# Phase 2 gate and node-logit evacuation from PSUM: work division between Scalar and Vector engines, with the matching buffers and semaphores

A Trainium2 kernel in raw Bass, reviewed for correctness before it was run.

## The reference

~~~python
import numpy as np
import jax
import jax.numpy as jnp
def _softmax(x, axis=-1):
    return jax.nn.softmax(x, axis=axis)
def _gelu(x):
    return jax.nn.gelu(x, approximate=True)
def _silu(x):
    return jax.nn.silu(x)
def _sigmoid(x):
    return jax.nn.sigmoid(x)
def _layernorm(x, axis=-1, eps=1e-05):
    m = jnp.mean(x, axis=axis, keepdims=True)
    v = jnp.var(x, axis=axis, keepdims=True)
    return (x - m) / jnp.sqrt(v + eps)
def _scatter_add(tgt, idx, src, axis=0):
    return tgt.at[idx].add(src)
def _segment_sum(src, seg, n):
    return jax.ops.segment_sum(src, seg, n)
kernel_name = 'mk_vit_tower_cls_d1_tok_img768_r4_6610c6'
def setup_inputs(seed: int=0):
    np.random.seed(seed)
    _w = jnp.asarray
    def _rec_inputs():
        import jax
        import jax.numpy as jnp
        _rk = jax.random.key(seed)
        x = 7.57192e-06 + 1.00007 * jax.random.normal(jax.random.fold_in(_rk, 1), (128, 224, 224, 3), jnp.float32)
        cls_tok = 0.02 * jax.random.normal(jax.random.fold_in(_rk, 5), (1, 1, 192), jnp.float32)
        return (x, cls_tok)
    x, cls_tok = _rec_inputs()
    def _L0_tok_setup():
        import jax, jax.numpy as jnp
        import numpy as np
        PATCH = 16
        DIM = 192
        EPS = 0.001
        def _shifts(x):
            zw = jnp.zeros_like(x[:, :, :1, :])
            right = jnp.concatenate([zw, x[:, :, :-1, :]], axis=2)
            left = jnp.concatenate([x[:, :, 1:, :], zw], axis=2)
            zh = jnp.zeros_like(x[:, :1, :, :])
            down = jnp.concatenate([zh, x[:, :-1, :, :]], axis=1)
            up = jnp.concatenate([x[:, 1:, :, :], zh], axis=1)
            return [right, left, down, up]
        def _patchify(x, p):
            b, H, W, C = x.shape
            hh, ww = (H // p, W // p)
            x = x.reshape(b, hh, p, ww, p, C)
            x = x.transpose(0, 1, 3, 2, 4, 5)
            return x.reshape(b, hh * ww, p * p * C)
        key = jax.random.key(seed)
        k1, k2 = jax.random.split(key)
        b, H, Wd, C = (64, 224, 224, 3)
        F = PATCH * PATCH * 5 * C
        x = jax.random.normal(k1, (b, H, Wd, C), dtype=jnp.float32)
        gamma = jnp.ones((F,), dtype=jnp.float32)
        beta = jnp.zeros((F,), dtype=jnp.float32)
        W = jax.random.normal(k2, (F, DIM), dtype=jnp.float32)
        bb = jnp.zeros((DIM,), dtype=jnp.float32)
        return {'x': x, 'gamma': gamma, 'beta': beta, 'W': W, 'b': bb}
    _L0_tok_all = _L0_tok_setup()
    _L0_tok_in = {k: v for k, v in _L0_tok_all.items() if k in ('gamma', 'beta', 'W', 'b')}
    del _L0_tok_all
    def _L0_attn_setup():
        import jax, jax.numpy as jnp
        import numpy as np
        def depthwise_conv1d(x, w, pad):
            return jax.lax.conv_general_dilated(x, w, window_strides=(1,), padding=[(pad, pad)], dimension_numbers=('NCH', 'OIH', 'NCH'), feature_group_count=x.shape[1])
        key = jax.random.key(seed)
        ks = jax.random.split(key, 6)
        B, L, D, F = (2, 512, 192, 64)
        return {'x': jax.random.normal(ks[0], (B, L, D), jnp.float32), 'w_in': jax.random.normal(ks[1], (D, 4 * D), jnp.float32) * D ** (-0.5), 'b_in': jnp.zeros((4 * D,), jnp.float32), 'w_filt': jax.random.normal(ks[2], (F, D), jnp.float32) * F ** (-0.5), 'b_filt': jnp.zeros((D,), jnp.float32), 'w_short': jax.random.normal(ks[3], (D, 1, 3), jnp.float32) * 0.5, 'b_short': jnp.zeros((D,), jnp.float32), 'w_out': jax.random.normal(ks[4], (D, D), jnp.float32) * D ** (-0.5), 'b_out': jnp.zeros((D,), jnp.float32)}
    _L0_attn_all = _L0_attn_setup()
    _L0_attn_in = {k: v for k, v in _L0_attn_all.items() if k in ('w_in', 'b_in', 'w_filt', 'b_filt', 'w_short', 'b_short', 'w_out', 'b_out')}
    del _L0_attn_all
    def _L0_ffn_setup():
        import jax, jax.numpy as jnp
        import numpy as np
        DEPTH = 11
        def _fff_forward(inputs, weights_in, weights_out, depth=DEPTH):
            B, S, _ = inputs.shape
            n_nodes = weights_in.shape[0]
            max_index = n_nodes - 1
            all_logits = jnp.einsum('bsd,nd->bsn', inputs, weights_in)
            def step(prev_idx, _):
                sel = jnp.clip(prev_idx, 0, max_index)
                logits = jnp.take_along_axis(all_logits, sel[..., None], axis=-1)[..., 0]
                new_idx = jnp.clip(2 * sel + 1 + (logits > 0).astype(sel.dtype), 0, max_index)
                return (new_idx, (logits, new_idx))
            idx0 = jnp.zeros((B, S), dtype=jnp.int32)
            _, (logits_seq, idx_seq) = jax.lax.scan(step, idx0, None, length=depth - 1)
            logits = jnp.concatenate([jnp.zeros((1, B, S), all_logits.dtype), logits_seq], axis=0)
            node_idx = jnp.concatenate([idx0[None], idx_seq], axis=0)
            act = jax.nn.gelu(logits, approximate=False)
            onehot = jax.nn.one_hot(node_idx, n_nodes, dtype=act.dtype)
            coeff = jnp.einsum('dbs,dbsn->bsn', act, onehot)
            return jnp.einsum('bsn,nd->bsd', coeff, weights_out)
        key = jax.random.key(seed)
        k1, k2, k3 = jax.random.split(key, 3)
        B, S, D = (4, 1024, 192)
        n_nodes = 2 * DEPTH - 1
        return {'inputs': jax.random.normal(k1, (B, S, D), dtype=jnp.float32), 'weights_in': jax.random.normal(k2, (n_nodes, D), dtype=jnp.float32), 'weights_out': jax.random.normal(k3, (n_nodes, D), dtype=jnp.float32)}
    _L0_ffn_all = _L0_ffn_setup()
    _L0_ffn_in = {k: v for k, v in _L0_ffn_all.items() if k in ('weights_in', 'weights_out')}
    del _L0_ffn_all
    return {'x': x, 'cls_tok': cls_tok, 'L0_tok_gamma': _L0_tok_in['gamma'], 'L0_tok_beta': _L0_tok_in['beta'], 'L0_tok_W': _L0_tok_in['W'], 'L0_tok_b': _L0_tok_in['b'], 'L0_attn_w_in': _L0_attn_in['w_in'], 'L0_attn_b_in': _L0_attn_in['b_in'], 'L0_attn_w_filt': _L0_attn_in['w_filt'], 'L0_attn_b_filt': _L0_attn_in['b_filt'], 'L0_attn_w_short': _L0_attn_in['w_short'], 'L0_attn_b_short': _L0_attn_in['b_short'], 'L0_attn_w_out': _L0_attn_in['w_out'], 'L0_attn_b_out': _L0_attn_in['b_out'], 'L0_ffn_weights_in': _L0_ffn_in['weights_in'], 'L0_ffn_weights_out': _L0_ffn_in['weights_out']}
def reference(x, cls_tok, L0_tok_gamma, L0_tok_beta, L0_tok_W, L0_tok_b, L0_attn_w_in, L0_attn_b_in, L0_attn_w_filt, L0_attn_b_filt, L0_attn_w_short, L0_attn_b_short, L0_attn_w_out, L0_attn_b_out, L0_ffn_weights_in, L0_ffn_weights_out):
    import jax
    import jax.numpy as jnp
    def _L0_tok_ref(x, gamma, beta, W, b):
        import jax, jax.numpy as jnp
        import numpy as np
        PATCH = 16
        DIM = 192
        EPS = 0.001
        def _shifts(x):
            zw = jnp.zeros_like(x[:, :, :1, :])
            right = jnp.concatenate([zw, x[:, :, :-1, :]], axis=2)
            left = jnp.concatenate([x[:, :, 1:, :], zw], axis=2)
            zh = jnp.zeros_like(x[:, :1, :, :])
            down = jnp.concatenate([zh, x[:, :-1, :, :]], axis=1)
            up = jnp.concatenate([x[:, 1:, :, :], zh], axis=1)
            return [right, left, down, up]
        def _patchify(x, p):
            b, H, W, C = x.shape
            hh, ww = (H // p, W // p)
            x = x.reshape(b, hh, p, ww, p, C)
            x = x.transpose(0, 1, 3, 2, 4, 5)
            return x.reshape(b, hh * ww, p * p * C)
        x5 = jnp.concatenate([x] + _shifts(x), axis=-1)
        tokens = _patchify(x5, PATCH)
        mu = jnp.mean(tokens, axis=-1, keepdims=True)
        var = jnp.mean(jnp.square(tokens - mu), axis=-1, keepdims=True)
        ln = (tokens - mu) * jax.lax.rsqrt(var + EPS) * gamma + beta
        return jnp.einsum('bnf,fd->bnd', ln, W) + b
    def _L0_attn_ref(x, w_in, b_in, w_filt, b_filt, w_short, b_short, w_out, b_out):
        import jax, jax.numpy as jnp
        import numpy as np
        def depthwise_conv1d(x, w, pad):
            return jax.lax.conv_general_dilated(x, w, window_strides=(1,), padding=[(pad, pad)], dimension_numbers=('NCH', 'OIH', 'NCH'), feature_group_count=x.shape[1])
        B, L, D = x.shape
        F = w_filt.shape[0]
        x_short = depthwise_conv1d(x.transpose(0, 2, 1), w_short, 1).transpose(0, 2, 1) + b_short
        proj = x @ w_in + b_in
        x_proj, z_proj, v1, v2 = jnp.split(proj, 4, axis=-1)
        z = jax.nn.silu(z_proj)
        t = jnp.arange(L, dtype=jnp.float32)[:, None]
        f = jnp.arange(F, dtype=jnp.float32)[None, :]
        pos_basis = jnp.sin(t * f / F)
        filt = (pos_basis @ w_filt + b_filt).T
        conv = depthwise_conv1d(x_proj.transpose(0, 2, 1), filt[:, None, :], L // 2)[:, :, :L]
        y = conv.transpose(0, 2, 1) * v1 * v2 * z
        return (y + x_short) @ w_out + b_out
    def _L0_ffn_ref(inputs, weights_in, weights_out):
        import jax, jax.numpy as jnp
        import numpy as np
        DEPTH = 11
        def _fff_forward(inputs, weights_in, weights_out, depth=DEPTH):
            B, S, _ = inputs.shape
            n_nodes = weights_in.shape[0]
            max_index = n_nodes - 1
            all_logits = jnp.einsum('bsd,nd->bsn', inputs, weights_in)
            def step(prev_idx, _):
                sel = jnp.clip(prev_idx, 0, max_index)
                logits = jnp.take_along_axis(all_logits, sel[..., None], axis=-1)[..., 0]
                new_idx = jnp.clip(2 * sel + 1 + (logits > 0).astype(sel.dtype), 0, max_index)
                return (new_idx, (logits, new_idx))
            idx0 = jnp.zeros((B, S), dtype=jnp.int32)
            _, (logits_seq, idx_seq) = jax.lax.scan(step, idx0, None, length=depth - 1)
            logits = jnp.concatenate([jnp.zeros((1, B, S), all_logits.dtype), logits_seq], axis=0)
            node_idx = jnp.concatenate([idx0[None], idx_seq], axis=0)
            act = jax.nn.gelu(logits, approximate=False)
            onehot = jax.nn.one_hot(node_idx, n_nodes, dtype=act.dtype)
            coeff = jnp.einsum('dbs,dbsn->bsn', act, onehot)
            return jnp.einsum('bsn,nd->bsd', coeff, weights_out)
        return _fff_forward(inputs, weights_in, weights_out)
    h = _L0_tok_ref(x, L0_tok_gamma, L0_tok_beta, L0_tok_W, L0_tok_b)
    h = jnp.concatenate([jnp.broadcast_to(cls_tok, (h.shape[0], 1, h.shape[2])), h], axis=1)
    h = h + _L0_attn_ref(_layernorm(h, axis=-1), L0_attn_w_in, L0_attn_b_in, L0_attn_w_filt, L0_attn_b_filt, L0_attn_w_short, L0_attn_b_short, L0_attn_w_out, L0_attn_b_out)
    h = h + _L0_ffn_ref(_layernorm(h, axis=-1), L0_ffn_weights_in, L0_ffn_weights_out)
    return h
_drawn_inputs = setup_inputs
def setup_inputs(seed=0):
    import zlib
    import numpy as np
    out = dict(_drawn_inputs(seed))
    spreads = {'L0_tok_gamma': (1.0, 0.2),
     'L0_tok_beta': (0.0, 0.1),
     'L0_tok_b': (0.0, 2.0),
     'L0_attn_b_in': (0.0, 0.1),
     'L0_attn_b_filt': (0.0, 0.1),
     'L0_attn_b_short': (0.0, 0.8),
     'L0_attn_b_out': (0.0, 2.0)}
    factors = {}
    for name, (base, spread) in spreads.items():
        noise = np.random.default_rng([zlib.crc32(name.encode()), seed]).standard_normal(out[name].shape)
        drawn = base * np.exp(spread * noise) if base else spread * noise
        out[name] = jnp.asarray(drawn.astype(out[name].dtype))
    for name, factor in factors.items():
        out[name] = (out[name] * factor).astype(out[name].dtype)
    return out
~~~

## The kernel before

This version failed with a data race:

~~~text
PsumBankConflict: PSUM bank conflict (core 0): Activation READ(psum) and the earlier DVE READ(psum) both use PSUM bank 4, partitions 0-31, and nothing orders them: the earlier instruction is DVE instruction #1187 and engine Activation is only synchronized with DVE instructions through #1171. Two engines may not access one 2048-byte PSUM bank within the same 32-partition quadrant at the same time, reads included and whether or not their bytes overlap (here partitions 0-127 on DVE and 0-127 on Activation): the bank is one single-ported RAM per partition and the hardware does not arbitrate. On trn2 the NEFF runs to completion and NRT reports TRAINIUM_NC_ERROR_TYPE_PSUM_COLLISION (NRT_EXEC_COMPLETED_WITH_ERR, code 1004), a colliding read can return corrupted data and a colliding Activation or DVE write is mostly dropped; measured for every pairing of a PE write, an Activation read or write and a DVE read or write in one block, clean across quadrants and across banks. Order the two with a semaphore wait, or put them on different banks. (neuron-cc's scheduler fences such pairs, in a pass concourse does not run; Tile serializes the accesses to each PSUM bank.)
Prior Instruction I-3521 : DVE TensorTensor wait:S[zv_in_psum]>=2 out=[dt.float32@gate0_124_set:[[896, 128], [224, 2], [1, 192]]] in=[dt.float32@psum_set+2048:[[4096, 128], [224, 2], [1, 192]], dt.float32@szv0_122_set:[[384, 128], [1, 384]]] op=AluOpType.mult  update:S[gate_ready]++1
[cut]
~~~

Parts that the change does not touch are left out, as marked.

~~~python
import numpy as np
import concourse.bass as bass
from concourse import mybir
F32 = mybir.dt.float32
F32R = mybir.dt.float32r
ALU = mybir.AluOpType
ACT = mybir.ActivationFunctionType
AXIS = mybir.AxisListType
NIMG, IMG, CH, PATCH, DIM = 128, 224, 3, 16, 192
GRID = IMG // PATCH
NTOK = GRID * GRID + 1
QUAD = 4
NBATCH = -(-NTOK // QUAD)
PTOK = NBATCH * QUAD
HALF = DIM // 2
ROWF = IMG * CH
LEAD, PITCH = 4, 680
BAND = PATCH + 2
PXF = PATCH * CH
NFEAT = PATCH * PATCH * 5 * CH
NSHIFT = 5
RINGF = PXF + 2 * CH
PATF = BAND * RINGF
NCHUNK = 8
COPY_POOL = (3, 8, 13)
PATCH_SLOT = [2 if w in COPY_POOL else (w - sum(v < w for v in COPY_POOL)) % 2 for w in range(GRID)]
WCOL = DIM + 2
KROW = NFEAT // 128
HCOL = DIM + 3
SPAD = NTOK // 2
# ... lines 31 to 33 left out
HANK = TAP0 + NTOK
GPADW = 424
CG = 8
NGROUP = DIM // CG
FFREQ = 64
NODES, NODEX = 21, 32
DIMN = DIM + NODEX
INNER = 15
TOK_EPS, LN_EPS = 1e-3, 1e-5
PIXEL_OF = ((0, 0), (0, -1), (0, 1), (-1, 0), (1, 0))
COPY_GAP = 1200
COPY_AT = [s * COPY_GAP + 111 - (di + 1) * RINGF - (dj + 1) * CH for s, (di, dj) in enumerate(PIXEL_OF)]
# ... lines 46 to 57 left out
def build(nc, x, cls_tok, gamma, beta, W, tok_b, w_in, b_in, w_filt, b_filt, w_short, b_short,
          w_out, b_out, wn_in, wn_out, c_basis, c_count, out):
    def dram(name, shape):
        return nc.dram_tensor(name, shape, F32, kind="Internal").ap()
# ... lines 62 to 126 left out
    nodes = pr2.take("nodes", [NODEX, DIM])
    node_m = pr2.take("node_mean", [NODEX, 1])
    cls_h = pr2.take("cls_h", [128, HCOL])
    cls6 = pr2.take("cls6", [128, 6])
    cls_v = pr2.take("cls_v", [128, 1])
    r2 = Region(big)
    win = r2.take("win", [HALF + 1, 2, 3 * DIM + DIMN])
    win_hi = r2.take("win_hi", [HALF + 1, 2, 3 * DIM + DIMN], F32R)
    win_lo = r2.take("win_lo", [HALF + 1, 2, 3 * DIM + DIMN], F32R)
    hin = [r2.take(f"hin{s}", [128, QUAD, HCOL]) for s in range(2)]
    xn = [r2.take(f"xn{s}", [128, QUAD, DIM]) for s in range(2)]
    xnT = [r2.take(f"xnT{s}", [HALF, 2, QUAD + 2, 128]) for s in range(2)]
    xn_hi = [r2.take(f"xn_hi{s}", [HALF + 1, 2, QUAD * 128], F32R) for s in range(2)]
    xn_lo = [r2.take(f"xn_lo{s}", [HALF + 1, 2, QUAD * 128], F32R) for s in range(2)]
    silu = [r2.take(f"silu{p}", [128, 2, DIM]) for p in range(2)]
    szv = [r2.take(f"szv{p}", [128, 2, DIM]) for p in range(2)]
    gate = [r2.take(f"gate{s}", [128, QUAD, DIMN]) for s in range(2)]
    short = [r2.take(f"short{s}", [HALF, 2, QUAD * 128]) for s in range(2)]
    proj = [r2.take(f"proj{s}", [HALF, 2, QUAD, 128]) for s in range(2)]
    woT = zeros[0:HALF, 0:2 * (DIM + 1)].rearrange("p (h k) -> p h k", h=2)
    r3 = Region(big)
    Y = r3.take("Y", [128, PTOK, DIM])
    after_y = r3.at
    src0 = [r3.take(f"src0_{s}", [TAP0, CG, 128]) for s in range(2)]
    src1 = [r3.take(f"src1_{s}", [TAP1L, CG, 128]) for s in range(2)]
    toep = [r3.take(f"toep{s}", [TAP0, CG, HANK]) for s in range(2)]
    r4 = Region(after_y)
    gy = [r4.take(f"gy{s}", [128, QUAD, DIMN]) for s in range(2)]
    lgh = [r4.take(f"lgh{s}", [128, QUAD, NODEX]) for s in range(2)]
    sh = [r4.take(f"sh{s}", [HALF, 2, QUAD * 128]) for s in range(2)]
    hb = [r4.take(f"hb{s}", [128, QUAD, HCOL]) for s in range(2)]
# ... lines 158 to 171 left out
    coefT = r4.take("coefT", [128, 128])
    assert max(r1.at, r2.at, r3.at, r4.at) <= nc.sbuf_usable_end, (r1.at, r2.at, r3.at, r4.at)
    assert pr.at <= big + 8 * BAND * PITCH and pr2.at <= prep_end, (pr.at, pr2.at, prep_end)
    ps = nc.alloc_psum_tensor("psum", [128, 8, 512], F32)
    S = nc.alloc_semaphore
    BIAS_STEP = 13
# ... lines 178 to 185 left out
    band_loaded = [S(f"band_loaded{s}") for s in range(2)]
    ring_zeroed = S("ring_zeroed")
    patch_dve, patch_pool = S("patch_dve"), S("patch_pool")
    xT_in_psum, xT_hi_ready, xT_lo_ready = S("xT_in_psum"), S("xT_hi_ready"), S("xT_lo_ready")
    tok_in_psum, tok_copied = S("tok_in_psum"), S("tok_copied")
    core_squared, edge_squared, edges_summed = S("core_squared"), S("edge_squared"), S("edges_summed")
    tvar_ready, trstd_ready, h_ready, hstat_ready = S("tvar_ready"), S("trstd_ready"), S("h_ready"), S("hstat_ready")
    h_stored = [S(f"h_stored{s}") for s in range(2)]
    h_made, bn_made = S("h_made"), S("bn_made")
    dve_step = S("dve_step")
    pool_step = S("pool_step")
    win_loaded, win_split, win_his, win_nodes = S("win_loaded"), S("win_split"), S("win_his"), S("win_nodes")
    hin_loaded = [S(f"hin_loaded{s}") for s in range(2)]
    xn_ready, xnT_in_psum, xnT_ready, xn_hi_ready, xn_lo_ready = (
        S("xn_ready"), S("xnT_in_psum"), S("xnT_ready"), S("xn_hi_ready"), S("xn_lo_ready"))
    halo_ready, centre_ready, short_ready = S("halo_ready"), S("centre_ready"), S("short_ready")
    zv_in_psum, silu_ready, gate_ready = S("zv_in_psum"), S("silu_ready"), S("gate_ready")
    proj_in_psum, proj_ready, node_kept = S("proj_in_psum"), S("proj_ready"), S("node_kept")
    gate_stored = [S(f"gate_stored{s}") for s in range(2)]
    short_stored = [S(f"short_stored{s}") for s in range(2)]
    proj_stored = [S(f"proj_stored{s}") for s in range(2)]
    taps_loaded = [S(f"taps_loaded{s}") for s in range(2)]
    conv_in_psum, conv_kept_act, conv_kept_dve, y_padded = (
        S("conv_in_psum"), S("conv_kept_act"), S("conv_kept_dve"), S("y_padded"))
    gy_loaded = [S(f"gy_loaded{s}") for s in range(2)]
    hb_loaded = [S(f"hb_loaded{s}") for s in range(2)]
    wo_turned, wo_copied, wo_nodes = S("wo_turned"), S("wo_copied"), S("wo_nodes")
    y_ready, yT_in_psum, u_ready, mix_in_psum, h2_ready = (
        S("y_ready"), S("yT_in_psum"), S("u_ready"), S("mix_in_psum"), S("h2_ready"))
    var_ready, rstd_ready = S("var_ready"), S("rstd_ready")
    lgh_ready, logit_ready = S("lgh_ready"), S("logit_ready")
    gel_ready, coef_ready, coefT_in_psum, coefT_ready = (
        S("gel_ready"), S("coef_ready"), S("coefT_in_psum"), S("coefT_ready"))
    node_in_psum, out_ready, tree_set = S("node_in_psum"), S("out_ready"), S("tree_set")
    out_stored = [S(f"out_stored{s}") for s in range(2)]
    def wait(eng, sem, value):
        if not isinstance(value, int) or value > 0:
            eng.wait_ge(sem, value)
    def hold(eng, sem, value):
        if not isinstance(value, int) or value > 0:
            eng.wait_ge(sem, value)
# ... lines 227 to 256 left out
    def lay_out(eng, n, s, ww):
        slot = PATCH_SLOT[ww]
        back = next(d for d in range(1, GRID + 1) if PATCH_SLOT[(ww - d) % GRID] == slot)
        if not isinstance(n, int) or n >= back:
            hold(eng, xT_in_psum, n - back + 1) if eng is nc.gpsimd else eng.wait_ge(xT_in_psum, n - back + 1)
        at = LEAD - CH + PXF * ww
        return eng.tensor_copy(patch[slot][:, 0:PATF].rearrange("p (r f) -> p r f", f=RINGF),
# ... lines 264 to 274 left out
    with nc.Block() as block:
        @block.sync
        def _(sp):
# ... lines 278 to 325 left out
            def left_band(hh):
                hold(sp, patch_dve, (GRID - len(COPY_POOL)) * (hh - 1))
                hold(sp, patch_pool, len(COPY_POOL) * (hh - 1))
            load_band(1, 1, 0, BAND)
            with sp.Fori(0, (GRID - 4) // 2) as j:
                for k in range(2):
                    hh = 2 * j + 2 + k
                    left_band(hh)
                    hold(sp, edge_squared, 2 * (hh - 1))
                    sp.wait_ge(core_squared, GRID * (hh - 1))
                    load_band(hh, k, 0, BAND)
                    store_h(hh - 2, k)
            for hh in (GRID - 2, GRID - 1):
                s = hh % 2
                left_band(hh)
                hold(sp, edge_squared, 2 * (hh - 1))
                sp.wait_ge(core_squared, GRID * (hh - 1))
                if hh == GRID - 1:
                    sp.dma_start(band[s][:, BAND - 1, LEAD:LEAD + ROWF], zeros[:, :]).then_inc(ring_zeroed, 16)
                    sp.wait_ge(ring_zeroed, 32)
                    load_band(hh, s, 0, BAND - 1)
                else:
                    load_band(hh, s, 0, BAND)
                store_h(hh - 2, s)
# ... lines 350 to 361 left out
            load_hin(0, 0)
            def step2(i, s, turn, on):
                if on(0) and on(-1):
                    wait(sp, xn_ready, i)
                    load_hin(i + 1, 1 - s)
                if on(1):
                    b, p = i - 1, 1 - s
                    sp.wait_ge(short_ready, 2 * b + 2)
                    sp.dma_start(short_scr[:, :, bass.ds(QUAD * b, QUAD), :].rearrange("p h l b -> p h (l b)"),
                                 short[p][:, :, :]).then_inc(short_stored[p], 16)
                    for hf in range(2):
                        sp.wait_ge(proj_ready, 2 * b + hf + 1)
                        dst = proj_scr[bass.ds(QUAD * b, QUAD), hf * HALF:(hf + 1) * HALF, :]
                        sp.dma_start(dst.rearrange("l d b -> d l b"), proj[p][:, hf, :, :]).then_inc(proj_stored[p], 16)
                    sp.wait_ge(gate_ready, 2 * b + 2)
                    sp.wait_ge(node_kept, 2 * b + 2)
                    sp.dma_start(gate_scr[:, bass.ds(QUAD * b, QUAD), :], gate[p][:, :, :]).then_inc(gate_stored[p], 16)
            batches(sp, step2, 1)
            for s in range(2):
                n = NBATCH // 2
                sp.wait_ge(short_stored[s], 16 * n)
                sp.wait_ge(proj_stored[s], 32 * n)
                sp.wait_ge(gate_stored[s], 16 * n)
            leave(sp, 2)
            def load_group(g, s):
                sem = taps_loaded[s]
                win0 = bass.AP(tensor=filt_scr.tensor, offset=g * (CG * GPADW), ap=[[1, TAP0], [GPADW, CG], [1, HANK]])
                sp.dma_start(toep[s][:, :, :], win0).then_inc(sem, 16)
                sp.dma_start(src0[s][:, :, :], proj_scr[0:TAP0, bass.ds(g * CG, CG), :]).then_inc(sem, 16)
                sp.dma_start(src1[s][:, :, :], proj_scr[TAP0:PTOK, bass.ds(g * CG, CG), :]).then_inc(sem, 16)
            load_group(0, 0)
# ... lines 393 to 395 left out
                    g = 2 * j + s
                    sp.wait_ge(conv_in_psum, 2 * g + 2)
                    load_group(g + 2, s)
            leave(sp, 3)
            def load_gates(i, s):
                sp.dma_start(gy[s][:, :, :], gate_scr[:, bass.ds(QUAD * i, QUAD), :]).then_inc(gy_loaded[s], 16)
                sp.dma_start(sh[s][:, :, :], short_scr[:, :, bass.ds(QUAD * i + 1, QUAD), :].rearrange("p h l b -> p h (l b)"))\
                    .then_inc(gy_loaded[s], 16)
            def load_h(i, s):
                sp.dma_start(hb[s][:, :, :], h_scr[:, bass.ds(QUAD * i, QUAD), :]).then_inc(hb_loaded[s], 16)
            for i in range(2):
                load_gates(i, i)
                load_h(i, i)
            def step4(i, s, turn, on):
                if on(-2):
                    sp.wait_ge(yT_in_psum, 2 * i + 2)
                    sp.wait_ge(u_ready, 2 * i + 2)
                    sp.wait_ge(lgh_ready, i + 1)
                    load_gates(i + 2, s)
                if on(2):
                    b = i - 2
                    sp.wait_ge(out_ready, 2 * b + 2)
                    n = NTOK - QUAD * (NBATCH - 1) if isinstance(b, int) and b == NBATCH - 1 else QUAD
                    sp.dma_start(out[:, bass.ds(QUAD * b, n), :], ob[s][:, 0:n, :]).then_inc(out_stored[s], 16)
                if on(-2):
                    sp.wait_ge(h2_ready, 2 * i + 2)
                    load_h(i + 2, s)
            batches(sp, step4, 2)
            for s in range(2):
                sp.wait_ge(out_stored[s], 16 * NBATCH // 2)
        @block.gpsimd
        def _(pool):
            nc.gpsimd.memset(ident[:, :], 0.0).then_inc(ident_set, 1)
            nc.gpsimd.memset(wf[:, :, :], 0.0).then_inc(prep_pool, 1)
            pool.wait_ge(ident_set, 1)
            nc.gpsimd.affine_select(out=ident[:, :], in_=ident[:, :], compare_op=ALU.not_equal, fill=1.0,
                                    base=0, pattern=[[-1, 128]], channel_multiplier=1).then_inc(ident_set, 1)
            pool.wait_ge(prep_dve, 2)
            pool.wait_ge(consts_set, 7)
            nc.gpsimd.tensor_tensor(cls_h[:, DIM + 1:DIM + 2], cls_v[:, :], half_neg[:, 0:1], ALU.pow).then_inc(cls_step, 1)
            pool.wait_ge(cls_step, 1)
# ... lines 437 to 448 left out
            def rsqrt_h(hh, s):
                hold(pool, h_ready, hh + 1)
                nc.gpsimd.tensor_scalar(hvar[:, :], htile[s][:, :, DIM + 1], LN_EPS, None, ALU.add).then_inc(pool_step, 1)
                pool.wait_ge(pool_step, 2 * hh + 1)
# ... lines 453 to 456 left out
            def tile(hh, s, turn, first, last):
                if not first:
                    rsqrt_tokens(hh - 1, 1 - s)
                hold(pool, band_loaded[s], 16 * (turn + 1))
                for ww in COPY_POOL:
                    lay_out(nc.gpsimd, GRID * hh + ww, s, ww).then_inc(patch_pool, 1)
# ... lines 463 to 486 left out
            def nodes_of_h(i, s, loads):
                pool.wait_ge(hb_loaded[s], 16 * loads)
                wait(pool, logit_ready, i - 1)
                nc.gpsimd.tensor_tensor(lgh[s][:, :, :], gy[s][:, :, DIM:DIMN],
                                        hb[s][:, :, DIM + 2:HCOL].to_broadcast([128, QUAD, NODEX]), ALU.mult).then_inc(lgh_ready, 1)
            gated(0, 0, 1)
            nodes_of_h(0, 0, 1)
# ... lines 494 to 504 left out
        def _(act_e):
# ... lines 506 to 508 left out
            def tile(hh, s, turn, first, last):
                act_e.wait_ge(band_loaded[s], 16 * (turn + 1))
                for ww in range(GRID):
# ... lines 512 to 517 left out
                    nc.scalar.activation(xT_hi[ww % 2][:, :, :].rearrange("p c b -> p (c b)"),
                                         ps[:, k:k + 2, :].rearrange("p k b -> p (k b)"), ACT.Copy).then_inc(xT_hi_ready, 1)
                    if ww == 0 and not first:
                        wait(act_e, tvar_ready, hh - 1)
                    v = LEAD + PXF * ww
                    wait(act_e, core_squared, n)
                    nc.scalar.activation(sq_core, band[s][:, 1:1 + PATCH, v:v + PXF], ACT.Square,
                                         accum_out=core_sum[s][:, ww:ww + 1]).then_inc(core_squared, 1)
                    if ww == 2:
                        wait(act_e, edges_summed, 3 * hh)
                        rows = bass.AP(tensor=band[s][:, :, :].tensor, offset=band[s][:, 0, LEAD:LEAD + 1].offset,
                                       ap=[band[s][:, :, :].ap[0], [PATCH * PITCH, 2], [PITCH, 2], [1, ROWF]])
# ... lines 530 to 533 left out
                    if not (first and ww == 0):
                        copy_token(n - 1, s if ww else 1 - s, (ww - 1) % GRID, hh if ww else hh - 1, first)
                if last:
                    copy_token(GRID * GRID - 1, s, GRID - 1, hh, False)
            def copy_token(n, s, ww, hh, first):
                act_e.wait_ge(tok_in_psum, n + 1)
                if ww == 0 and not first:
                    wait(act_e, h_ready, hh - 1)
                nc.scalar.activation(praw[s][:, ww, :], ps[:, 4 + ww % 2, 0:WCOL], ACT.Copy).then_inc(tok_copied, 1)
            bands(act_e, tile)
            leave(act_e, 1)
            act_e.wait_ge(win_loaded, 32)
            act_e.wait_ge(win_nodes, 2)
            nc.scalar.activation(win_hi[0:HALF, 0, :], win[0:HALF, 0, :], ACT.Copy).then_inc(win_his, 1)
            nc.scalar.activation(win_hi[:, 1, :], win[:, 1, :], ACT.Copy).then_inc(win_his, 1)
            def step2(i, s, turn, on):
                if on(0):
                    for hf in range(2):
                        act_e.wait_ge(xnT_in_psum, 2 * i + hf + 1)
                        if hf == 0 and not (isinstance(i, int) and i < 2):
                            act_e.wait_ge(short_ready, 2 * i - 2)
                            act_e.wait_ge(halo_ready, 5 + i - 1)
                            act_e.wait_ge(xn_lo_ready, 2 * i - 2)
                        nc.scalar.activation(xnT[s][:, hf, 2:2 + QUAD, :], ps[0:HALF, hf, :], ACT.Copy).then_inc(xnT_ready, 1)
                    for hf in range(2):
                        act_e.wait_ge(xnT_ready, 2 * i + hf + 1)
                        if hf == 0:
                            wait(act_e, proj_in_psum, 2 * i - 2)
                            wait(act_e, zv_in_psum, 4 * i - 4)
                        nc.scalar.activation(xn_hi[s][0:HALF, hf, :], xnT[s][:, hf, 2:2 + QUAD, :], ACT.Copy).then_inc(xn_hi_ready, 1)
                    act_e.wait_ge(halo_ready, 5 + i)
                    for hf in range(2):
                        if hf == 0:
                            wait(act_e, short_stored[s], 16 * turn)
                        nc.scalar.activation(short[s][:, hf, :], xnT[s][:, hf, 1:1 + QUAD, :], ACT.Identity,
                                             bias=taps_b[:, hf:hf + 1], scale=taps[:, hf, 1:2]).then_inc(centre_ready, 1)
                if on(1):
                    b, p = i - 1, 1 - s
                    for pr_ in range(2):
                        act_e.wait_ge(zv_in_psum, 4 * b + 2 * pr_ + 1)
                        nc.scalar.activation(silu[pr_][:, :, :], ps[:, 2 + 3 * pr_:4 + 3 * pr_, 0:DIM], ACT.Silu).then_inc(silu_ready, 1)
                        if pr_ == 0:
                            for hf in range(2):
                                act_e.wait_ge(proj_in_psum, 2 * b + hf + 1)
                                if hf == 0:
                                    wait(act_e, proj_stored[p], 32 * (turn - 1 if s == 0 else turn))
                                nc.scalar.activation(proj[p][:, hf, :, :], ps[0:HALF, hf, :], ACT.Copy).then_inc(proj_ready, 1)
                    for pr_ in range(2):
                        act_e.wait_ge(zv_in_psum, 4 * b + 2 * pr_ + 2)
                        if pr_ == 0:
                            wait(act_e, gate_stored[p], 16 * (turn - 1 if s == 0 else turn))
                        nc.scalar.activation(gate[p][:, 2 * pr_:2 * pr_ + 2, DIM:DIMN],
                                             ps[:, 4 + 3 * pr_, 0:2 * DIMN].rearrange("p (l d) -> p l d", l=2)[:, :, DIM:DIMN],
                                             ACT.Copy).then_inc(node_kept, 1)
            batches(act_e, step2, 1)
            leave(act_e, 2)
            with act_e.Fori(0, NGROUP // 2) as j:
                for s in range(2):
                    g = 2 * j + s
                    act_e.wait_ge(conv_in_psum, 2 * g + 1)
                    v = ps[:, 4 * s:4 * s + 2, 0:2 * NTOK].rearrange("p k (c l) -> p l k c", c=2)[:, ::-1, :, :]
                    dst = Y[:, 0:NTOK, bass.ds(CG * g, 4)].rearrange("p l (k c) -> p l k c", k=2)
                    nc.scalar.activation(dst, v, ACT.Copy).then_inc(conv_kept_act, 1)
            leave(act_e, 3)
            def step4(i, s, turn, on):
                if on(1):
                    b = i - 1
                    act_e.wait_ge(coefT_in_psum, b + 1)
                    wait(act_e, node_in_psum, 2 * b)
                    nc.scalar.activation(coefT[:, :], ps[:, 4, 0:128], ACT.Copy).then_inc(coefT_ready, 1)
                if on(0):
                    act_e.wait_ge(logit_ready, i + 1)
                    act_e.wait_ge(rstd_ready, i + 1)
                    wait(act_e, coef_ready, i)
                    for q in range(QUAD):
                        nc.scalar.activation(gel[:, q, :], logit[:, q, :], ACT.Gelu,
# ... lines 610 to 612 left out
        def _(dve):
# ... lines 614 to 658 left out
            CHAIN = 9
# ... lines 660 to 698 left out
            def finish(hh, s, ww):
                if ww == 0:
# ... lines 701 to 711 left out
                    link(nc.vector.scalar_tensor_tensor(sum_a[:, :], sum_a[:, :], 1.0 / NFEAT, musq[:, :], ALU.mult, ALU.subtract), hh, 8)
                    wait(dve, trstd_ready, hh)
                    nc.vector.tensor_scalar(tvar[:, :], sum_a[:, :], 0.0, TOK_EPS, ALU.max, ALU.add).then_inc(tvar_ready, 1)
                end = ww == GRID - 1
# ... lines 716 to 731 left out
            def slot_turn(hh, s):
                return hh // 2 if isinstance(hh, int) else turn_of[0]
            turn_of = [0]
            first_slice = [2 + 11 * w // GRID for w in range(GRID)]
            FINISH = [[[w for w in range(GRID) if min(first_slice[w] + d, GRID - 1) == ww] for ww in range(GRID)]
                      for d in range(3)]
            def tile_outer(hh, s, turn, first, last):
                turn_of[0] = turn if s == 1 else turn - 1
                tile(hh, s, turn, first, last)
            bands(dve, tile_outer)
# ... lines 742 to 758 left out
            def step2(i, s, turn, on):
                if on(0):
                    if on(-1):
                        norm(i + 1, 1 - s, turn + (1 if s == 1 else 0))
                    for hf in range(2):
                        dve.wait_ge(xn_hi_ready, 2 * i + hf + 1)
                        if hf == 0:
                            wait(dve, proj_in_psum, 2 * i - 2)
                            wait(dve, zv_in_psum, 4 * i - 4)
                        nc.vector.tensor_tensor(xn_lo[s][0:HALF, hf, :], xnT[s][:, hf, 2:2 + QUAD, :].rearrange("p l b -> p (l b)"),
                                                xn_hi[s][0:HALF, hf, :].bitcast(F32), ALU.subtract).then_inc(xn_lo_ready, 1)
                    for hf in range(2):
                        dve.wait_ge(centre_ready, 2 * i + hf + 1)
                        nc.vector.scalar_tensor_tensor(short[s][:, hf, :], xnT[s][:, hf, 0:QUAD, :].rearrange("p l b -> p (l b)"),
                                                       taps[:, hf, 0:1], short[s][:, hf, :], ALU.mult, ALU.add).then_inc(left_ready, 1)
                    for hf in range(2):
                        dve.wait_ge(left_ready, 2 * i + hf + 1)
                        nc.vector.scalar_tensor_tensor(short[s][:, hf, :], xnT[s][:, hf, 2:2 + QUAD, :].rearrange("p l b -> p (l b)"),
                                                       taps[:, hf, 2:3], short[s][:, hf, :], ALU.mult, ALU.add).then_inc(short_ready, 1)
                if on(1):
                    b, p = i - 1, 1 - s
                    for pr_ in range(2):
                        dve.wait_ge(silu_ready, 2 * b + pr_ + 1)
                        nc.vector.tensor_tensor(szv[pr_][:, :, :], ps[:, 2 + 3 * pr_:4 + 3 * pr_, DIM:2 * DIM],
                                                silu[pr_][:, :, :], ALU.mult).then_inc(szv_ready, 1)
                        dve.wait_ge(szv_ready, 2 * b + pr_ + 1)
                        dve.wait_ge(zv_in_psum, 4 * b + 2 * pr_ + 2)
                        if pr_ == 0:
                            wait(dve, gate_stored[p], 16 * (turn - 1 if s == 0 else turn))
                        nc.vector.tensor_tensor(gate[p][:, 2 * pr_:2 * pr_ + 2, 0:DIM],
                                                ps[:, 4 + 3 * pr_, 0:2 * DIMN].rearrange("p (l d) -> p l d", l=2)[:, :, 0:DIM],
                                                szv[pr_][:, :, :], ALU.mult).then_inc(gate_ready, 1)
            left_ready, szv_ready = S("left_ready"), S("szv_ready")
            batches(dve, step2, 1)
            leave(dve, 2)
            dve.wait_ge(wo_turned, 1)
            nc.vector.tensor_copy(woT[:, :, :], ps[0:HALF, 0:2, 0:DIM + 1]).then_inc(wo_copied, 1)
            dve.wait_ge(wo_turned, 2)
            nc.vector.tensor_copy(w_out_sb[0:HALF, 0, DIM:DIMN], ps[0:HALF, 2, 0:NODEX]).then_inc(wo_nodes, 1)
            nc.vector.tensor_copy(w_out_sb[:, 1, DIM:DIMN], ps[0:HALF + 1, 3, 0:NODEX]).then_inc(wo_nodes, 1)
            with dve.Fori(0, NGROUP // 2) as j:
                for s in range(2):
                    g = 2 * j + s
                    dve.wait_ge(conv_in_psum, 2 * g + 2)
                    v = ps[:, 4 * s + 2:4 * s + 4, 0:2 * NTOK].rearrange("p k (c l) -> p l k c", c=2)[:, ::-1, :, :]
                    dst = Y[:, 0:NTOK, bass.ds(CG * g + 4, 4)].rearrange("p l (k c) -> p l k c", k=2)
                    nc.vector.tensor_copy(dst, v).then_inc(conv_kept_dve, 1)
            leave(dve, 3)
            for s in range(2):
# ... lines 808 to 812 left out
            def add_short(i, s, loads):
                dve.wait_ge(gy_loaded[s], 32 * loads)
                for hf in range(2):
                    dve.wait_ge(yT_in_psum, 2 * i + hf + 1)
                    if hf == 0:
                        wait(dve, mix_in_psum, 2 * i - 2)
                    nc.vector.tensor_tensor(uT[s][0:HALF, hf, :], ps[0:HALF, hf, :], sh[s][:, hf, :], ALU.add)\
                        .then_inc(u_ready, 1)
            def add_h(b, s, k):
                dve.wait_ge(node_in_psum, 2 * b + k + 1)
                nc.vector.tensor_tensor(ob[s][:, 2 * k:2 * k + 2, :],
                                        ps[:, 6 + k, 0:2 * DIM].rearrange("p (l d) -> p l d", l=2),
                                        h2[s][:, 2 * k:2 * k + 2, :], ALU.add).then_inc(out_ready, 1)
            VISITS = 6
            def walk(b, k):
# ... lines 828 to 831 left out
                if k < 2:
                    ins = nc.vector.tensor_scalar(branch[:, :, :, k], logit[:, :, 0:INNER], 0.0, None, (ALU.is_le, ALU.is_gt)[k])
                else:
                    n = 2 ** (k - 2)
                    p0 = n - 1
# ... lines 837 to 840 left out
            def coefficients(b, between):
# ... lines 842 to 847 left out
                nc.vector.tensor_reduce(tail[:, :], act[:, :, INNER:NODEX - 1], AXIS.X, ALU.add).then_inc(act_step, 1)
                wait(dve, coefT_in_psum, b)
                kids = coef[:, :, 1:NODEX - 1].rearrange("p q (n c) -> p q n c", c=2)
                nc.vector.tensor_tensor(kids, branch[:, :, :, :],
# ... lines 852 to 857 left out
            def step4(i, s, turn, on):
                if on(-1):
                    add_short(i + 1, 1 - s, turn + s + 1)
                def between(k):
                    if on(2):
                        if k == 0:
                            wait(dve, out_stored[s], 16 * (turn - 1))
                        add_h(i - 2, s, k)
                if on(1):
# ... lines 867 to 870 left out
                if on(0):
                    dve.wait_ge(hb_loaded[s], 16 * (turn + 1))
                    for k in range(2):
                        dve.wait_ge(mix_in_psum, 2 * i + k + 1)
                        if k == 0:
                            wait(dve, out_ready, 2 * i - 2)
                        nc.vector.tensor_tensor(h2[s][:, 2 * k:2 * k + 2, :],
                                                ps[:, 2 + k, 0:2 * DIMN].rearrange("p (l d) -> p l d", l=2)[:, :, 0:DIM],
                                                hb[s][:, 2 * k:2 * k + 2, 0:DIM], ALU.add).then_inc(h2_ready, 1)
                    dve.wait_ge(lgh_ready, i + 1)
                    wait(dve, gel_ready, QUAD * i)
                    nc.vector.tensor_tensor(logit[:, :, :].rearrange("p (k l) n -> p k l n", k=2),
                                            ps[:, 2:4, 0:2 * DIMN].rearrange("p k (l d) -> p k l d", l=2)[:, :, :, DIM:DIMN],
                                            lgh[s][:, :, :].rearrange("p (k l) n -> p k l n", k=2), ALU.add).then_inc(logit_ready, 1)
                    dve.wait_ge(h2_ready, 2 * i + 2)
                    for q in range(QUAD):
                        ins = nc.vector.bn_stats(bn4[:, q, :], h2[s][:, q, :])
# ... lines 888 to 895 left out
                    dve.wait_ge(stat_step, 2 * i + 2)
                    wait(dve, rstd_ready, i)
                    nc.vector.tensor_scalar(var4[:, :], mv4[:, :, 1], LN_EPS, None, ALU.add).then_inc(var_ready, 1)
                    for k in range(3, VISITS):
# ... lines 900 to 902 left out
        def _(pe):
# ... lines 904 to 958 left out
            K = (HALF, HALF + 1)
# ... lines 960 to 966 left out
            def step2(i, s, turn, on):
                if on(0):
                    pe.wait_ge(xn_ready, i + 1)
                    for hf in range(2):
                        if isinstance(i, int) and i == 1:
                            pe.wait_ge(xnT_ready, hf + 1)
                        elif not isinstance(i, int) or i >= 2:
                            pe.wait_ge(proj_ready, 2 * (i - 2) + hf + 1)
                        for q in range(QUAD):
                            last = nc.tensor.transpose(ps[0:HALF, hf, 128 * q:128 * q + 128],
                                                       xn[s][:, q, hf * HALF:(hf + 1) * HALF], ident[:, :])
                        last.then_inc(xnT_in_psum, 1)
                if on(1):
                    b, p = i - 1, 1 - s
                    def tok(q):
                        return lambda hf: (xn_hi[p][0:K[hf], hf, 128 * q:128 * q + 128], xn_lo[p][0:K[hf], hf, 128 * q:128 * q + 128])
                    pe.wait_ge(xn_hi_ready, 2 * b + 2)
                    pe.wait_ge(xn_lo_ready, 2 * b + 2)
                    for pr_ in range(2):
                        if not isinstance(b, int) or b >= 1:
                            pe.wait_ge(gate_ready, 2 * (b - 1) + pr_ + 1)
                            pe.wait_ge(node_kept, 2 * (b - 1) + pr_ + 1)
                        for q in range(2):
                            last = split3(ps[:, 2 + 3 * pr_ + q, 0:2 * DIM], tok(2 * pr_ + q),
                                          lambda hf: (win_hi[0:K[hf], hf, DIM:3 * DIM], win_lo[0:K[hf], hf, DIM:3 * DIM]))
                        last.then_inc(zv_in_psum, 1)
                        for q in range(2):
                            last = split3(ps[:, 4 + 3 * pr_, DIMN * q:DIMN * (q + 1)], tok(2 * pr_ + q),
                                          lambda hf: (win_hi[0:K[hf], hf, 3 * DIM:], win_lo[0:K[hf], hf, 3 * DIM:]))
                        last.then_inc(zv_in_psum, 1)
                        if pr_ == 0:
                            for mh in range(2):
                                if on(0):
                                    pe.wait_ge(xnT_ready, 2 * i + mh + 1)
                                else:
                                    pe.wait_ge(proj_ready, 2 * b - 1 + mh)
                                last = split3(ps[0:HALF, mh, :],
                                              lambda hf: (win_hi[0:K[hf], hf, mh * HALF:(mh + 1) * HALF],
                                                          win_lo[0:K[hf], hf, mh * HALF:(mh + 1) * HALF]),
                                              lambda hf: (xn_hi[p][0:K[hf], hf, :], xn_lo[p][0:K[hf], hf, :]))
                                last.then_inc(proj_in_psum, 1)
            batches(pe, step2, 1)
            leave(pe, 2)
# ... lines 1010 to 1041 left out
            def turn_y(i, s):
                pe.wait_ge(y_ready, i + 1)
                for hf in range(2):
                    wait(pe, u_ready, 2 * i - 1 + hf if not isinstance(i, int) or i >= 1 else 0)
                    for q in range(QUAD):
                        last = nc.tensor.transpose(ps[0:HALF, hf, 128 * q:128 * q + 128],
                                                   gy[s][:, q, hf * HALF:(hf + 1) * HALF], ident[:, :])
                    last.then_inc(yT_in_psum, 1)
            turn_y(0, 0)
            def step4(i, s, turn, on):
                if on(-1):
                    turn_y(i + 1, 1 - s)
                if on(2):
                    b = i - 2
                    pe.wait_ge(coefT_ready, b + 1)
                    wait(pe, out_ready, 2 * b)
                    for k in range(2):
                        nc.tensor.matmul(ps[:, 6 + k, 0:2 * DIM], coefT[:, :],
                                         node_out[:, 2 * k:2 * k + 2, :].rearrange("p l d -> p (l d)"), start=True, stop=True)\
                            .then_inc(node_in_psum, 1)
                if on(0):
                    pe.wait_ge(u_ready, 2 * i + 2)
                    wait(pe, logit_ready, i)
                    for k in range(2):
                        for q in range(2):
# ... lines 1067 to 1077 left out
NAMES = ["x", "cls_tok", "L0_tok_gamma", "L0_tok_beta", "L0_tok_W", "L0_tok_b", "L0_attn_w_in", "L0_attn_b_in",
         "L0_attn_w_filt", "L0_attn_b_filt", "L0_attn_w_short", "L0_attn_b_short", "L0_attn_w_out", "L0_attn_b_out",
         "L0_ffn_weights_in", "L0_ffn_weights_out"]
def kernel(**inputs):
# ... lines 1082 to 1086 left out
    args = [nc.dram_tensor(f"in_{n}", a.shape, F32, kind="ExternalInput").ap() for n, a in arrays.items()]
    result = nc.dram_tensor("out_0", (NIMG, NTOK, DIM), F32, kind="ExternalOutput").ap()
# ... lines 1089 to 1092 left out
~~~

## The change

In phase 2, one PSUM bank holds the gate projection (192 columns) and the node logits (32 columns) of two tokens. The Vector engine now evacuates both with one multiply: each `szv` buffer is widened to `DIMN` columns and its last 32 are set to 1.0 once, so the logits pass through unchanged. The Scalar engine's separate copy and its `node_kept` semaphore go away, leaving each of these banks a single reader. The store-side waits of phase 4 are also written through the `hold` helper.

~~~diff
--- before.py
+++ after.py
@@ -138,9 +138,9 @@
     xnT = [r2.take(f"xnT{s}", [HALF, 2, QUAD + 2, 128]) for s in range(2)]
     xn_hi = [r2.take(f"xn_hi{s}", [HALF + 1, 2, QUAD * 128], F32R) for s in range(2)]
     xn_lo = [r2.take(f"xn_lo{s}", [HALF + 1, 2, QUAD * 128], F32R) for s in range(2)]
     silu = [r2.take(f"silu{p}", [128, 2, DIM]) for p in range(2)]
-    szv = [r2.take(f"szv{p}", [128, 2, DIM]) for p in range(2)]
+    szv = [r2.take(f"szv{p}", [128, 2, DIMN]) for p in range(2)]
     gate = [r2.take(f"gate{s}", [128, QUAD, DIMN]) for s in range(2)]
     short = [r2.take(f"short{s}", [HALF, 2, QUAD * 128]) for s in range(2)]
     proj = [r2.take(f"proj{s}", [HALF, 2, QUAD, 128]) for s in range(2)]
     woT = zeros[0:HALF, 0:2 * (DIM + 1)].rearrange("p (h k) -> p h k", h=2)
@@ -197,11 +197,12 @@
     win_loaded, win_split, win_his, win_nodes = S("win_loaded"), S("win_split"), S("win_his"), S("win_nodes")
     hin_loaded = [S(f"hin_loaded{s}") for s in range(2)]
     xn_ready, xnT_in_psum, xnT_ready, xn_hi_ready, xn_lo_ready = (
         S("xn_ready"), S("xnT_in_psum"), S("xnT_ready"), S("xn_hi_ready"), S("xn_lo_ready"))
+    ones_set = S("ones_set")
     halo_ready, centre_ready, short_ready = S("halo_ready"), S("centre_ready"), S("short_ready")
     zv_in_psum, silu_ready, gate_ready = S("zv_in_psum"), S("silu_ready"), S("gate_ready")
-    proj_in_psum, proj_ready, node_kept = S("proj_in_psum"), S("proj_ready"), S("node_kept")
+    proj_in_psum, proj_ready = S("proj_in_psum"), S("proj_ready")
     gate_stored = [S(f"gate_stored{s}") for s in range(2)]
     short_stored = [S(f"short_stored{s}") for s in range(2)]
     proj_stored = [S(f"proj_stored{s}") for s in range(2)]
     taps_loaded = [S(f"taps_loaded{s}") for s in range(2)]
@@ -373,9 +374,8 @@
                         sp.wait_ge(proj_ready, 2 * b + hf + 1)
                         dst = proj_scr[bass.ds(QUAD * b, QUAD), hf * HALF:(hf + 1) * HALF, :]
                         sp.dma_start(dst.rearrange("l d b -> d l b"), proj[p][:, hf, :, :]).then_inc(proj_stored[p], 16)
                     sp.wait_ge(gate_ready, 2 * b + 2)
-                    sp.wait_ge(node_kept, 2 * b + 2)
                     sp.dma_start(gate_scr[:, bass.ds(QUAD * b, QUAD), :], gate[p][:, :, :]).then_inc(gate_stored[p], 16)
             batches(sp, step2, 1)
             for s in range(2):
                 n = NBATCH // 2
@@ -407,19 +407,19 @@
                 load_gates(i, i)
                 load_h(i, i)
             def step4(i, s, turn, on):
                 if on(-2):
-                    sp.wait_ge(yT_in_psum, 2 * i + 2)
-                    sp.wait_ge(u_ready, 2 * i + 2)
-                    sp.wait_ge(lgh_ready, i + 1)
+                    hold(sp, yT_in_psum, 2 * i + 2)
+                    hold(sp, u_ready, 2 * i + 2)
+                    hold(sp, lgh_ready, i + 1)
                     load_gates(i + 2, s)
                 if on(2):
                     b = i - 2
-                    sp.wait_ge(out_ready, 2 * b + 2)
+                    hold(sp, out_ready, 2 * b + 2)
                     n = NTOK - QUAD * (NBATCH - 1) if isinstance(b, int) and b == NBATCH - 1 else QUAD
                     sp.dma_start(out[:, bass.ds(QUAD * b, n), :], ob[s][:, 0:n, :]).then_inc(out_stored[s], 16)
                 if on(-2):
-                    sp.wait_ge(h2_ready, 2 * i + 2)
+                    hold(sp, h2_ready, 2 * i + 2)
                     load_h(i + 2, s)
             batches(sp, step4, 2)
             for s in range(2):
                 sp.wait_ge(out_stored[s], 16 * NBATCH // 2)
@@ -577,15 +577,8 @@
                                 act_e.wait_ge(proj_in_psum, 2 * b + hf + 1)
                                 if hf == 0:
                                     wait(act_e, proj_stored[p], 32 * (turn - 1 if s == 0 else turn))
                                 nc.scalar.activation(proj[p][:, hf, :, :], ps[0:HALF, hf, :], ACT.Copy).then_inc(proj_ready, 1)
-                    for pr_ in range(2):
-                        act_e.wait_ge(zv_in_psum, 4 * b + 2 * pr_ + 2)
-                        if pr_ == 0:
-                            wait(act_e, gate_stored[p], 16 * (turn - 1 if s == 0 else turn))
-                        nc.scalar.activation(gate[p][:, 2 * pr_:2 * pr_ + 2, DIM:DIMN],
-                                             ps[:, 4 + 3 * pr_, 0:2 * DIMN].rearrange("p (l d) -> p l d", l=2)[:, :, DIM:DIMN],
-                                             ACT.Copy).then_inc(node_kept, 1)
             batches(act_e, step2, 1)
             leave(act_e, 2)
             with act_e.Fori(0, NGROUP // 2) as j:
                 for s in range(2):
@@ -778,18 +771,21 @@
                 if on(1):
                     b, p = i - 1, 1 - s
                     for pr_ in range(2):
                         dve.wait_ge(silu_ready, 2 * b + pr_ + 1)
-                        nc.vector.tensor_tensor(szv[pr_][:, :, :], ps[:, 2 + 3 * pr_:4 + 3 * pr_, DIM:2 * DIM],
+                        nc.vector.tensor_tensor(szv[pr_][:, :, 0:DIM], ps[:, 2 + 3 * pr_:4 + 3 * pr_, DIM:2 * DIM],
                                                 silu[pr_][:, :, :], ALU.mult).then_inc(szv_ready, 1)
                         dve.wait_ge(szv_ready, 2 * b + pr_ + 1)
                         dve.wait_ge(zv_in_psum, 4 * b + 2 * pr_ + 2)
                         if pr_ == 0:
                             wait(dve, gate_stored[p], 16 * (turn - 1 if s == 0 else turn))
-                        nc.vector.tensor_tensor(gate[p][:, 2 * pr_:2 * pr_ + 2, 0:DIM],
-                                                ps[:, 4 + 3 * pr_, 0:2 * DIMN].rearrange("p (l d) -> p l d", l=2)[:, :, 0:DIM],
+                        nc.vector.tensor_tensor(gate[p][:, 2 * pr_:2 * pr_ + 2, :],
+                                                ps[:, 4 + 3 * pr_, 0:2 * DIMN].rearrange("p (l d) -> p l d", l=2),
                                                 szv[pr_][:, :, :], ALU.mult).then_inc(gate_ready, 1)
             left_ready, szv_ready = S("left_ready"), S("szv_ready")
+            for p in range(2):
+                nc.vector.memset(szv[p][:, :, DIM:], 1.0).then_inc(ones_set, 1)
+            dve.wait_ge(ones_set, 2)
             batches(dve, step2, 1)
             leave(dve, 2)
             dve.wait_ge(wo_turned, 1)
             nc.vector.tensor_copy(woT[:, :, :], ps[0:HALF, 0:2, 0:DIM + 1]).then_inc(wo_copied, 1)
@@ -984,9 +980,8 @@
                     pe.wait_ge(xn_lo_ready, 2 * b + 2)
                     for pr_ in range(2):
                         if not isinstance(b, int) or b >= 1:
                             pe.wait_ge(gate_ready, 2 * (b - 1) + pr_ + 1)
-                            pe.wait_ge(node_kept, 2 * (b - 1) + pr_ + 1)
                         for q in range(2):
                             last = split3(ps[:, 2 + 3 * pr_ + q, 0:2 * DIM], tok(2 * pr_ + q),
                                           lambda hf: (win_hi[0:K[hf], hf, DIM:3 * DIM], win_lo[0:K[hf], hf, DIM:3 * DIM]))
                         last.then_inc(zv_in_psum, 1)
~~~

## The check

The check is the build for the chip, then a run in the instruction-level simulator with its race detector on. The run must end, and the outputs must be finite and agree with the reference within bounds. The ways it can end:

A. it passes
B. a data race: two accesses to the same memory (SBUF, PSUM or DRAM) that nothing orders, a PSUM bank conflict among them
C. a semaphore race: a wait that different increments can meet, or an increment or clear that is not ordered with a wait and can change what the wait sees
D. deadlock or hang: instructions wait on each other for ever, whether the build finds the cycle, the simulator stops, or the run times out
E. NaN or inf turns up in an output or on the way
F. wrong values: finite, but they differ from the reference by more than the check allows
G. a read of memory that was never written or still holds another tile's data, or an access out of bounds
H. the build refuses the kernel: no space, an operand or instruction that the hardware rules do not allow, or a check of the builder such as low-precision accumulation
I. the chip stops the program with an error

## The review, before the run

**Banks 4 and 7, the reported conflict.** The removed Activation copy was the only Scalar read of `ps[:, 4 + 3 * pr_, ...]`. PE now writes these banks and DVE alone reads them.
- DVE starts after `dve.wait_ge(zv_in_psum, 4 * b + 2 * pr_ + 2)`, which is posted after both `q` groups.
- PE rewrites after `pe.wait_ge(gate_ready, 2 * (b - 1) + pr_ + 1)`. That is the increment of the one instruction that now reads the whole 448 columns, so dropping `node_kept` loses nothing here.

**Banks 2-3 and 5-6.** ACT reads for `silu`, and DVE reads after `silu_ready`. PE returns after `gate_ready`, which follows both reads through `szv_ready`. The chain is ordered.

**Banks 0-1.** Only PE and ACT use them in phase 2.
- Transposes wait for `proj_ready` at `2 * (i - 2) + hf + 1`.
- The projection waits for `xnT_ready`, or on the last trip for `proj_ready` at `2 * b - 1 + mh`.
- None of these leaned on `node_kept`.

**ACT running further ahead.** It no longer waits for `zv_in_psum` at `4b+4` or for `gate_stored`. Its remaining writes carry their own ordering:
- `xnT` waits on `short_ready`, `halo_ready` and `xn_lo_ready`.
- `xn_hi` waits on `proj_in_psum` and `zv_in_psum` at `4 * i - 4`, which is exactly batch i-2 finished.
- `short` and `proj` wait for their stores.
- `silu[pr_]` is rewritten after `zv_in_psum` at `4b+2pr_+1`. PE posts that only after the previous batch's gate, which follows the DVE read of `silu`.

**`gate`.** DVE is now the only writer. It waits for `gate_stored[p]` before the first half. SP stores after `gate_ready >= 2 * b + 2`, which is two increments per batch and 100 over 50 batches. Only one store per slot can be in flight.

**`szv`.** The 1.0 columns are written before `batches(dve, step2, 1)` and fenced by `dve.wait_ge(ones_set, 2)`, two increments for two buffers. Later writes touch `0:DIM` only, so the ones survive every trip. The full-width read finds all 224 columns written. Its rewrite in the next batch is ordered through gate, PE and ACT.

**Space.** `szv` grows by 512 bytes per partition in total. Region 2 comes to about 90,464 bytes, below the 97,920 bytes of the two bands and far below the 153,600 of `Y`. The shifted `gate`, `short` and `proj` reach nothing beyond the band area. The memset reuses phase 1 memory, so it depends on `leave(dve, 1)`, as the other region 2 buffers do.

**Shapes and operands.** Output, PSUM input and `szv` slice are all [128, 2, 224] fp32. 448 floats are 1792 bytes, inside one bank. Only one tensor input is in PSUM, which the Trainium skill's PSUM page requires of a VectorE instruction.

**Numerics.** Multiplying by 1.0 in fp32 is exact, so the logits equal the earlier copy.

**`hold` in phase 4.** As far as it is printed, its body is the same as `wait`'s, and every argument is positive, so the waits themselves do not change.

**Deadlock.** The edit removes waits and adds one satisfied by two earlier DVE instructions. No new cycle appears.

**Later phases.** The earlier run stopped in the first gate batch, so phases 3 and 4 were not shown clean.
- Phase 3: ACT reads banks `4s..4s+1` and DVE reads `4s+2..4s+3`.
- Phase 4: ACT reads only bank 4, while DVE reads 0-3 and 6-7.
- PE's visible reuse waits (`u_ready`, `logit_ready`, `coefT_ready`, `out_ready`) match those reads.

**Least trust.** The phase 3 setup around `wo_turned` and `wo_nodes` deserves least, because the PE side is not shown. There DVE reads banks 0-3 just before the convolution fills them. Next is the node decision at zero, where a rounding difference could flip a branch. Any use of `node_kept` in unseen lines would stop the build, though all its visible uses are gone.

Chances: A 0.68, B 0.09, C 0.03, D 0.03, E 0.02, F 0.08, G 0.03, H 0.03, I 0.01.

Forecast: A.

## The result

The version passed the check.

## Why

The earlier run decides the main point. Its tool text names a DVE read and an Activation read of bank 4, partitions 0-31, that nothing orders. The printed DVE instruction waits for `S[zv_in_psum]>=2`. In `4 * b + 2 * pr_ + 2` that is `b = 0`, `pr_ = 0`, the first gate multiply.

In that version the Scalar copy of the logits waited for the same value, so one increment released both readers. They read different columns, 0-191 and 192-223 of each token. The message says that bytes do not matter, only bank and quadrant. The change deletes the Scalar copy, so in the printed phase 2 code banks 4 and 7 have one reader, DVE, and one writer, PE.

**Reuse of banks 4 and 7.** PE used to wait for two readers. Of those two waits it keeps `pe.wait_ge(gate_ready, 2 * (b - 1) + pr_ + 1)`. That is enough because the multiply that posts `gate_ready` reads all 448 columns. Had the logits moved to a second DVE instruction after the one that increments, the same wait would have freed the bank too early.

**Banks 2-3 and 5-6.** These still have two readers. ACT reads them for `silu`, and DVE reads them behind `dve.wait_ge(silu_ready, 2 * b + pr_ + 1)`. ACT's next read needs a new `zv_in_psum`, which PE posts only after `gate_ready` of the previous batch. In each batch `gate_ready` follows the DVE read through `szv_ready`.

**The ones columns.** `nc.vector.memset(szv[p][:, :, DIM:], 1.0).then_inc(ones_set, 1)` runs twice, and `dve.wait_ge(ones_set, 2)` stands before the loop. The wait orders the two directly, although writer and reader are both DVE; a version without it was not run, and later waits such as the one on `szv_ready` also stand before the first read. The Trainium skill's page on VectorE perf modes says that the pipeline drain does not make a same-engine read-after-write safe.

The `szv` write in the loop covers `0:DIM`, so the ones last all 50 batches. Without the memset, the 32 logit columns would be multiplied by memory that the kernel had not set to one. Multiplying by 1.0 leaves the logits as the copy did.

**The store.** Of the two waits in front of the gate store, SP keeps `gate_ready >= 2 * b + 2`. Both halves, logits included, are now written by the two instructions that post those increments. DVE waits for `gate_stored[p]` before refilling a slot, so ACT's copy of that wait could go.

**Space and phase 4.** Region 2 adds up to about 90,464 bytes. Region 3 starts at the same place and already needs 153,600 for `Y`, so the 512 bytes added to `szv` do not raise the maximum. `hold` and `wait` have the same printed body, and the phase 4 values are positive, so the waits themselves do not change.

**Not settled.** The first run stopped in the first gate batch, so of the two runs shown this pass is the first evidence for the rest of phase 2 and for phases 3 and 4. Parts of those phases, with `leave` and the DVE entry to phase 2, are left out above. There the pass shows the result and not the mechanism. The numeric margin is not shown either. Keeping the Scalar copy and making it wait for `gate_ready` was not run.

## On a chip

The Trainium skill's page on ScalarE activation LUTs says that each function is a piecewise cubic fitted to a per-function error budget, so `Silu` need not give the reference's bits. The node decisions compare logits with zero through `ALU.is_le` and `ALU.is_gt`, so a small difference upstream could flip a branch. Nothing shown tells how close any logit lies to zero.

## The review in hindsight

The forecast was right. The deciding step was to follow what the deleted copy and `node_kept` had protected: PE's reuse of banks 4 and 7, the store of `gate`, and ACT's pace. The review tied PE's reuse to "the increment of the one instruction that now reads the whole 448 columns", which is why one semaphore can stand in for two.

It also checked what ACT could overrun once freed of its late waits. The figure `4 * i - 4` for batch i-2 is correct, since that batch's last increment is the fourth of four. The space sum and the check of one PSUM input per DVE instruction hold as well.

It was right to say that the earlier failure proved nothing about phases 3 and 4. The 0.09 it kept for a race was reasonable given the unprinted PE lines around `wo_turned`. No real flaw stands out.

## What to carry to other kernels

When two engines read one PSUM bank after the same semaphore value, disjoint columns do not help: the tool message counts read against read as a conflict within a quadrant. Giving all reads of the bank to one engine removes that pair; the engine that writes the bank must still be ordered with the reader. Then check each wait that the removed engine's semaphore fed, and confirm that the increment that remains comes from the last instruction to touch the bank, or from one that is ordered after it. If the merge brings in constant columns, check that they are written and waited for before the loop and that no write in the loop covers them.
